# A change to a kernel

A Trainium2 kernel in raw Bass. Each change is traced through the code before it is run; then its result is given, and at the end why.

## The inputs

The reference program's inputs, by name, type and shape:

~~~text
x: float32 [3327, 256]
adj: float32 [3327, 3327]
L0_gnn_W: float32 [512, 256]
L0_gnn_a_w: float32 [256]
L0_gnn_a_b: float32 []
L0_gnn_fc_w: float32 [256, 256]
L0_gnn_fc_b: float32 [256]
L0_ffn_router_w: float32 [64, 256]
L0_ffn_w1: float32 [1024, 256]
L0_ffn_b1: float32 [1024]
L0_ffn_w2: float32 [256, 1024]
L0_ffn_b2: float32 [256]
L1_gnn_W_neigh: float32 [256, 256]
L1_gnn_b_neigh: float32 [256]
L1_gnn_W_self: float32 [256, 256]
L1_gnn_b_self: float32 [256]
L1_ffn_Wg: float32 [256, 8]
L1_ffn_bg: float32 [8]
L1_ffn_W1: float32 [8, 256, 1024]
L1_ffn_b1: float32 [8, 1024]
L1_ffn_W2: float32 [8, 512, 256]
L1_ffn_b2: float32 [8, 256]
~~~

## The kernel

This version passes the check below. Parts that the changes do not touch are left out, as marked.

~~~python
from contextlib import ExitStack
import concourse.bass as bass
from concourse import mybir
ALU = mybir.AluOpType
ACT = mybir.ActivationFunctionType
AX_X = mybir.AxisListType.X
F32 = mybir.dt.float32
F16 = mybir.dt.float16
BF16 = mybir.dt.bfloat16
F8 = mybir.dt.float8e4
I32 = mybir.dt.int32
ds = bass.ds
P = 128
N = 3327
T = -(-N // P)
NP = T * P
D = 256
KD = D // P
# ... lines 19 to 25 left out
def wait(eng, sem, value):
    if not (isinstance(value, int) and value <= 0):
        eng.wait_ge(sem, value)
# ... lines 29 to 50 left out
def settled(eng, passed, *waits):
    for sem, count in waits:
        wait(eng, sem, count)
    eng.sem_inc(passed, 1)
class RowNorm:
    def __init__(self, nc, ctx, make, name, stats):
        sb = lambda n: ctx.enter_context(nc.sbuf_tensor(f"{name}_{n}", [P, T], F32))
        self.nc, self.stats = nc, stats
        self.sum, self.mean, self.gap, self.gap2, self.m2, self.var_in, self.var, self.std, self.rstd = (
            sb(n) for n in ("sum", "mean", "gap", "gap2", "m2", "var_in", "var", "std", "rstd"))
# ... lines 61 to 66 left out
        step = Chain(dve, self.chain)
# ... lines 68 to 71 left out
        step.count = 3
# ... lines 73 to 76 left out
        step.count = 6
# ... lines 78 to 82 left out
    def normalise(self, h, rows, t):
        return self.nc.vector.tensor_scalar(h, rows, self.mean[:, ds(t, 1)], self.rstd[:, ds(t, 1)],
                                            ALU.subtract, ALU.mult)
class Chain:
    def __init__(self, eng, sem):
        self.eng, self.sem, self.count = eng, sem, 0
# ... lines 89 to 92 left out
def attention_scores(nc, t, dram):
    with ExitStack() as ctx:
        sb = lambda n, s, d=F32: ctx.enter_context(nc.sbuf_tensor(n, s, d))
        sem = semaphores(nc, ctx)
        X, H, S1, S2row, ident = t["X"], t["H"], t["S1"], t["S2row"], t["ident"]
# ... lines 98 to 100 left out
        ones = sb("ones", [P, P])
# ... lines 102 to 111 left out
        w_in, h_done, stats_done = sem("aw_in"), sem("a_h"), sem("a_stats")
# ... lines 113 to 115 left out
        block = ctx.enter_context(nc.Block())
# ... lines 117 to 119 left out
        def _(sp):
            for n, (a, b) in enumerate(XG):
                sp.dma_start(X[:, a:b, :], xv[:, a:b, :]).then_inc(x_in[n], 16)
            sp.dma_start(WT[:, :, :], dram["WT"].rearrange("(k p) n -> p k n", p=P)).then_inc(w_in, 16)
            sp.dma_start(awb[:, :, :], dram["awb"]).then_inc(w_in, 16)
            sp.dma_start(ab[:, :], dram["ab"]).then_inc(w_in, 16)
            sp.dma_start(ident[:, :], dram["ident"]).then_inc(w_in, 16)
            for n in range(len(XG)):
                sp.wait_ge(x_in[n], 16)
            sp.wait_ge(w_in, 64)
        @block.tensor
        def _(pe):
            pe.wait_ge(w_in, 64)
            for k in range(KD):
                mm = nc.tensor.matmul(psU[:, :], awb[:, k, :], WT[:, k, :], start=(k == 0), stop=(k == KD - 1))
            mm.then_inc(u_done, 1)
            pe.wait_ge(ones_set, 1)
            for n, (a, b) in enumerate(chunks):
                pe.wait_ge(diag_done, b)
                wait(pe, row_copied, n - 1)
                nc.tensor.matmul(psR[:, n % 2, 0:(b - a) * P], ones[:, :],
                                 diag[:, a:b, :].rearrange("p t j -> p (t j)"),
                                 start=True, stop=True).then_inc(row_done, 1)
        @block.scalar
        def _(act):
            act.wait_ge(u_done, 1)
            nc.scalar.copy(U[:, :], psU[:, :]).then_inc(u_copied, 1)
            norm.deviation(act)
            def tile_pair(i):
                for u in range(2):
                    act.wait_ge(h_done, i + u + 1)
                    nc.scalar.activation(H[:, i + u, 0:D], h[u][:, :], ACT.Copy, scale=H_SCALE).then_inc(hi_done, 1)
            pairs(act, tile_pair)
            for n, (a, b) in enumerate(chunks):
                act.wait_ge(row_done, n + 1)
                nc.scalar.copy(S2row[:, a * P:b * P], psR[:, n % 2, 0:(b - a) * P]).then_inc(row_copied, 1)
        @block.vector
        def _(dve):
            nc.vector.memset(ones[:, :], 1.0).then_inc(ones_set, 1)
            for n, (a, b) in enumerate(XG):
                dve.wait_ge(x_in[n], 16)
                for i in range(a, b):
                    nc.vector.bn_stats(t["stats"][:, i, :], X[:, i, :]).then_inc(stats_done, 1)
# ... lines 163 to 165 left out
            dve.wait_ge(w_in, 64)
            def tile_pair(i):
                for u in range(2):
                    wait(dve, s_done, 2 * (i + u) - 2)
                    wait(dve, lo_done, i + u - 1)
                    norm.normalise(h[u][:, :], X[:, i + u, :], i + u).then_inc(h_done, 1)
# ... lines 172 to 178 left out
                for u in range(2):
                    dve.wait_ge(hi_done, i + u + 1)
                    nc.vector.scalar_tensor_tensor(H[:, i + u, D:2 * D], h[u][:, :], H_SCALE, H[:, i + u, 0:D],
                                                   ALU.mult, ALU.subtract).then_inc(lo_done, 1)
# ... lines 183 to 191 left out
def graph_attention(nc, t, dram):
    with ExitStack() as ctx:
        sb = lambda n, s, d=F32: ctx.enter_context(nc.sbuf_tensor(n, s, d))
        sem = semaphores(nc, ctx)
        X, H, S1, S2row, ident, stats = t["X"], t["H"], t["S1"], t["S2row"], t["ident"], t["stats"]
# ... lines 197 to 216 left out
        ps = lambda n, s: ctx.enter_context(nc.psum_tensor(n, s, F32))
        psT = [ps(f"psT{u}", [P, 8 * P]) for u in range(2)]
# ... lines 219 to 226 stand in the diff
        straight_ready, sloped_ready = sem("b_straight"), sem("b_sloped")
        probs_ready, turned, hi_ready, lo_ready = (sem("b_probs"), sem("b_turned"),
# ... lines 229 to 232 left out
        block = ctx.enter_context(nc.Block())
        adjv = dram["adj"].rearrange("(t p) j -> t p j", p=P)
        slots = dram["slot_rows"].rearrange("(t s p) d -> t p s d", p=P, s=E1)
        FIRST, LAST, TOTAL = 4, T - 4, T + 3
        def live(t):
            return not isinstance(t, int) or 0 <= t < T
        @block.sync
        def _(sp):
            sp.dma_start(fcw[:, :, :], dram["fcw"].rearrange("(k p) n -> p k n", p=P)).then_inc(w_in, 16)
            sp.dma_start(fcb[:, :], dram["fcb"]).then_inc(w_in, 16)
            def load(t, u):
# ... lines 244 to 251 stand in the diff
            sp.wait_ge(zeroed, 16 * T)
        @block.gpsimd
        def _(pool):
            pool.wait_ge(w_in, 32)
            with pool.Fori(0, T) as i:
                nc.gpsimd.tensor_tensor(X[:, i, :], X[:, i, :], fcb[:, :], ALU.add).then_inc(biased, 1)
        @block.scalar
        def _(act):
# ... lines 260 to 297 left out
            act.wait_ge(pad_set, 4)
# ... lines 299 to 303 left out
            steps(act, iteration, FIRST, LAST, TOTAL)
# ... lines 305 to 311 stand in the diff
                settled(dve, mask_waits, (mask_ready, t + 1), (probs_ready, t - 1))
                nc.vector.tensor_tensor_reduce(score[u][:, 0:N], S2row[:, 0:N], bias[u][:, 0:N], 1.0, -2 * FAR,
                                               ALU.subtract, ALU.max, rowmax[u][:, :]).then_inc(masked_ready, 1)
            def shift(t, u):
                dve.wait_ge(masked_ready, t + 1)
                nc.vector.tensor_tensor(shifted[u][:, :], rowmax[u][:, :], S1[:, ds(t, 1)],
# ... lines 318 to 322 left out
            def exp_biases(t, u):
                dve.wait_ge(small, 2 * t + 2)
                nc.vector.tensor_tensor(straight[u][:, :], S1[:, ds(t, 1)], leaky[u][:, :],
                                        ALU.subtract).then_inc(shift_ready, 1)
                nc.vector.scalar_tensor_tensor(sloped[u][:, :], S1[:, ds(t, 1)], ALPHA, leaky[u][:, :], ALU.mult,
                                               ALU.subtract).then_inc(shift_ready, 1)
# ... lines 329 to 332 left out
            def lo(t, u, g):
                a, b = TG[g]
                dve.wait_ge(hi_ready, NG * t + g + 1)
                nc.vector.scalar_tensor_tensor(PTlo[u][:, a * P:b * P], psT[g % 2][:, 0:(b - a) * P], P_SCALE,
                                               PThi[u][:, a * P:b * P], ALU.mult, ALU.subtract).then_inc(lo_ready, 1)
            def invert_total(t, u):
                dve.wait_ge(probs_ready, t + 1)
                nc.vector.reciprocal(rtotal[:, ds(t, 1)], total[u][:, :]).then_inc(scale_ready, 1)
# ... lines 341 to 350 left out
            def add_projection(t):
                dve.wait_ge(biased, t + 1)
                dve.wait_ge(fc_ready, t + 1)
                nc.vector.tensor_tensor(X[:, t, :], psF[:, 0:D], X[:, t, :], ALU.add).then_inc(x_ready, 1)
            def row_stats(t):
                dve.wait_ge(x_ready, t + 1)
                nc.vector.bn_stats(stats[:, t, :], X[:, t, :]).then_inc(stats_done, 1)
# ... lines 358 to 392 left out
            dve.wait_ge(w_in, 32)
            steps(dve, iteration, FIRST, LAST, TOTAL)
        @block.tensor
        def _(pe):
            def turn(t, u, g):
# ... lines 398 to 401 left out
                wait(pe, lo_ready, NG * t + g - 1)
# ... lines 403 to 450 left out
def normalised_projection(nc, t, name, w_dram, width, out, bias=None, HT=None, H=None, after=None):
    with ExitStack() as ctx:
        make = semaphores(nc, ctx)
        sem = lambda n: make(f"{name}_{n}")
        X, ident = t["X"], t["ident"]
# ... lines 456 to 459 left out
        hT = [ctx.enter_context(nc.sbuf_tensor(f"{name}_hT{u}", [P, KD, P], F32)) for u in range(2)]
        psT = [ctx.enter_context(nc.psum_tensor(f"{name}_psT{u}", [P, 512], F32)) for u in range(2)]
        psO = [ctx.enter_context(nc.psum_tensor(f"{name}_psO{u}", [P, 512], F32)) for u in range(2)]
        w_in, turned, hT_ready, copied, projected, out_ready = (sem("w"), sem("turned"), sem("hT"), sem("copied"),
                                                                sem("projected"), sem("out"))
        hi_ready, lo_ready, bias_ready = sem("hi"), sem("lo"), sem("bias")
        if bias is not None:
            bias_sb = ctx.enter_context(nc.sbuf_tensor(name + "_bias", [P, 2, width], F32))
        block = ctx.enter_context(nc.Block())
        loads = 1 + len(bias or ())
        @block.sync
        def _(sp):
            sp.dma_start(W[:, :, :], w_dram.rearrange("(k p) n -> p k n", p=P)).then_inc(w_in, 16)
            if bias is not None:
                for n, b in enumerate(bias):
                    sp.dma_start(bias_sb[:, n, :], b).then_inc(w_in, 16)
            if after is not None:
                after(sp)
            sp.wait_ge(w_in, 16 * loads)
        @block.scalar
        def _(act):
            def tile_pair(i):
                for u in range(2):
                    if H is not None:
                        act.wait_ge(h_done, i + u + 1)
                        nc.scalar.activation(H[:, i + u, 0:D], h[u][:, :], ACT.Copy,
                                             scale=H_SCALE).then_inc(hi_ready, 1)
                    act.wait_ge(turned, i + u + 1)
                    wait(act, projected, i + u - 1)
                    nc.scalar.copy(hT[u][:, :, :].rearrange("p k n -> p (k n)"), psT[u][:, 0:D]).then_inc(hT_ready, 1)
                    if HT is not None:
                        nc.scalar.copy(HT[:, :, ds((i + u) * P, P)],
                                       psT[u][:, 0:D].rearrange("p (k n) -> p k n", k=KD)).then_inc(copied, 1)
            norm.deviation(act)
            pairs(act, tile_pair)
        @block.tensor
        def _(pe):
            def turn(t, u):
                pe.wait_ge(h_done, t + 1)
                wait(pe, copied if HT is not None else hT_ready, t - 1)
                for k in range(KD):
                    mm = nc.tensor.transpose(psT[u][:, k * P:(k + 1) * P], h[u][:, k * P:(k + 1) * P], ident[:, :])
                mm.then_inc(turned, 1)
            def iteration(t, u):
                if not isinstance(t, int) or t + 1 < T:
                    turn(t + 1, 1 - u)
                pe.wait_ge(hT_ready, t + 1)
                wait(pe, out_ready, t - 1)
                for k in range(KD):
                    mm = nc.tensor.matmul(psO[u][:, 0:width], hT[u][:, k, :], W[:, k, :], start=(k == 0),
                                          stop=(k == KD - 1))
                mm.then_inc(projected, 1)
            turn(0, 0)
            pe.wait_ge(w_in, 16 * loads)
            steps(pe, iteration, 2, T - 2, T)
        @block.vector
        def _(dve):
            def normalise(t, u):
                wait(dve, turned, t - 1)
                if H is not None:
                    wait(dve, lo_ready, t - 1)
                norm.normalise(h[u][:, :], X[:, t, :], t).then_inc(h_done, 1)
# ... lines 522 to 548 left out
class TopTwo:
    def __init__(self, nc, ctx, name, E):
        sb = lambda n, s, d=F32: ctx.enter_context(nc.sbuf_tensor(f"{name}_{n}", s, d))
        self.nc, self.E = nc, E
        self.descending = sb("descending", [P, E])
# ... lines 554 to 556 left out
        self.best = [sb(f"best{k}", [P, T]) for k in range(2)]
        self.one_hot = [sb(f"one_hot{k}", [P, T, E]) for k in range(2)]
    def steps(self, step, logits):
        nc, E, v = self.nc, self.E, self.nc.vector
        full = [P, T, E]
        for k in range(2):
            src = logits if k == 0 else self.rest
# ... lines 564 to 580 left out
E1 = 8
F1 = 512
KF = F1 // P
NS = (2 * NP - E1) // P + E1
SLOT_TILES = E1 * T
# ... lines 586 to 588 left out
def capacity_ffn(nc, t, dram):
    with ExitStack() as ctx:
        sb = lambda n, s, d=F32: ctx.enter_context(nc.sbuf_tensor(n, s, d))
        sem = semaphores(nc, ctx)
        X, HT, L = t["X"], t["HT"], t["L0"]
# ... lines 594 to 601 left out
        before = sb("before", [P, T, E0])
        sums = [sb(f"sums{k}", [P, T, E0]) for k in range(2)]
        tri = sb("tri", [P, P], F16)
        ones = sb("ones16", [P, P], F16)
        z, rz, e2, gate, held = (sb(n, [P, T]) for n in ("z", "rz", "e2", "gate", "held"))
        share = [sb(f"share{k}", [P, T]) for k in range(2)]
# ... lines 608 to 611 left out
        w1_in, w_in, r_in = sem("c_w1"), sem("c_w"), sem("c_r")
        hidden, active, y_done, y_copied = sem("c_hidden"), sem("c_active"), sem("c_y"), sem("c_ycp")
        chain, chosen_ready, counted, before_ready, exp_in, exp_out = (sem("c_chain"), sem("c_chosen"), sem("c_counted"),
                                                               sem("c_before"), sem("c_expin"), sem("c_expout"))
# ... lines 616 to 627 left out
        block = ctx.enter_context(nc.Block())
        W = T * E0 // RC
        @block.sync
        def _(sp):
            sp.dma_start(top.descending[:, :], dram["desc0"]).then_inc(r_in, 16)
            sp.dma_start(w1[:, :, :], dram["w1T"].rearrange("(k p) n -> p k n", p=P)).then_inc(w1_in, 16)
            sp.dma_start(b1[:, :], dram["b1c"]).then_inc(w1_in, 16)
            sp.dma_start(tri[:, :], dram["tri"]).then_inc(r_in, 16)
            sp.dma_start(ones[:, :], dram["ones"]).then_inc(r_in, 16)
            sp.dma_start(w2[:, :, :], dram["w2T"].rearrange("(k p) n -> p k n", p=P)).then_inc(w_in, 16)
            sp.dma_start(b2[:, :], dram["b2"]).then_inc(w_in, 16)
            def weights(e, u):
                if not isinstance(e, int) or e < E1:
                    wait(sp, parts_ready, e - 1)
                    sp.dma_start(stage[u][:, :], dram["eW1"][:, ds(e, 1), :].rearrange("p e n -> p (e n)")
                                 ).then_inc(stage_in[u], 16)
                if not isinstance(e, int) or e > 0:
                    sp.wait_ge(parts_ready, e)
                    sp.dma_start(dram["w1_parts"][:, ds(e - 1, 1), :].rearrange("p e n -> p (e n)"),
                                 parts[1 - u][:, :, :, :].rearrange("p k h n -> p (k h n)")
                                 ).then_inc(parts_stored[1 - u], 16)
            steps(sp, weights, 2, E1, E1 + 1)
            sp.wait_ge(r_in, 48)
            sp.wait_ge(w_in, 32)
            for u in range(2):
                sp.wait_ge(parts_stored[u], 8 * E1)
        @block.gpsimd
        def _(pool):
            def share_peak(e, u):
                settled(pool, peak_waits, (peak_ready, e + 1))
                pool.dma_start(dram["peaks"][ds(e, 1), :].rearrange("e p -> p e"), peak[u][:, :]).then_inc(peak_out, 16)
                settled(pool, peak_waits, (peak_out, 16 * (e + 1)))
                pool.dma_start(peaks[u][:, :], dram["peaks"][ds(e, 1), :].to_broadcast([P, P])).then_inc(peak_in[u], 16)
            steps(pool, share_peak, 2, E1, E1)
        @block.tensor
        def _(pe):
# ... lines 664 to 707 left out
        def _(act):
            def iteration(c, u):
                for m in range(MF):
                    act.wait_ge(hidden, MF * c + (m // 2 + 1) * 2)
                    if m == 0:
                        wait(act, y_done, 2 * (c - 1))
                    nc.scalar.activation(G[u][:, m, :], psH[m // 2 % 2][:, (m % 2) * CH:(m % 2 + 1) * CH], ACT.Gelu,
                                         bias=b1[:, m:m + 1]).then_inc(active, 1)
            def take(c):
                for s in range(2):
                    act.wait_ge(y_done, 2 * c + s + 1)
                    nc.scalar.copy(Y[:, c * 2 + s, :], psY[s][:, 0:D]).then_inc(y_copied, 1)
            act.wait_ge(w1_in, 32)
            iteration(0, 0)
            iteration(1, 1)
            take(0)
            act.wait_ge(exp_in, 1)
            nc.scalar.activation(top.rest[:, :, :], top.rest[:, :, :], ACT.Exp).then_inc(exp_out, 1)
            act.wait_ge(exp_in, 2)
            nc.scalar.activation(e2[:, :], held[:, :], ACT.Exp).then_inc(exp_out, 1)
            with act.Fori(2, NCH - 2, 2) as c:
                for u in range(2):
                    iteration(c + u, u)
                    take(c + u - 1)
            iteration(NCH - 1, (NCH - 1) % 2)
            take(NCH - 2)
            take(NCH - 1)
        @block.vector
        def _(dve):
            v = nc.vector
            step = Chain(dve, chain)
            full = [P, T, E0]
# ... lines 740 to 743 left out
            v.tensor_tensor(top.rest[:, :, :], L[:, :, :], wide(top.best[0][:, :], full),
                            ALU.subtract).then_inc(exp_in, 1)
            v.tensor_tensor(held[:, :], top.best[1][:, :], top.best[0][:, :], ALU.subtract).then_inc(exp_in, 1)
# ... lines 747 to 750 left out
            def split(e, u):
                dve.wait_ge(peak_in[u], 8 * (e - u) + 16)
                v.tensor_reduce(top_peak[:, :], peaks[u][:, :], AX_X, ALU.max).then_inc(scaled, 1)
# ... lines 754 to 764 left out
                rows = stage[u][:, :].rearrange("p (k n) -> p k n", k=KD)
                v.tensor_scalar(parts[u][:, :, 0, :], rows, w_scale[:, :], None, ALU.mult).then_inc(parts_hi, 1)
                dve.wait_ge(parts_hi, e + 1)
                v.scalar_tensor_tensor(parts[u][:, :, 1, :], rows, w_scale[:, :], parts[u][:, :, 0, :], ALU.mult,
                                       ALU.subtract).then_inc(parts_ready, 1)
# ... lines 770 to 797 left out
            def residual(i):
# ... lines 799 to 804 left out
                v.bn_stats(t["stats"][:, i, :], X[:, i, :]).then_inc(stats_done, 1)
            dve.wait_ge(w_in, 32)
# ... lines 807 to 822 left out
def mean_aggregation(nc, t, dram):
    with ExitStack() as ctx:
        sb = lambda n, s, d=F32: ctx.enter_context(nc.sbuf_tensor(n, s, d))
        sem = semaphores(nc, ctx)
        X, H, own, ident = t["X"], t["H"], t["own"], t["ident"]
# ... lines 828 to 833 left out
        agg = [sb(f"mean{u}", [P, D]) for u in range(2)]
        aggT = [sb(f"meanT{u}", [P, KD, P]) for u in range(2)]
        out = [sb(f"summed{u}", [P, D]) for u in range(2)]
        one_hot, best, slot_f, running = t["one_hot"], t["best"], t["slot_f"], t["running"]
        row_stats = [sb(f"row_stats{u}", [P, 6]) for u in range(2)]
        moments = sb("moments", [P, 2, 2])
        eps, std = sb("eps", [P, 1]), sb("std", [P, 2])
# ... lines 841 to 847 stand in the diff
        rank = sb("rank", [P, 2])
        placed = sb("placed", [P, 2, 2, E1])
        chosen = sb("chosen1", [P, 2, E1], F16)
        tri, ones = sb("tri1", [P, P], F16), t["ones"]
        slot_i = sb("slot_i", [P, 2, 2], I32)
# ... lines 853 to 858 left out
        w_in, half_ready, ones_set = sem("d_w"), sem("d_half"), sem("d_ones")
# ... lines 860 to 864 left out
        h_ready, h_turned, hT_ready, logits_done = sem("d_h"), sem("d_h_turned"), sem("d_hT"), sem("d_logits")
        logits_taken, chain, chosen_ready, counted = (sem("d_taken"), sem("d_chain"), sem("d_chosen"), sem("d_counted"))
        placed_ready = sem("d_placed")
        counts_taken, rows_ready, scatter_waits, scattered = (sem("d_counts_taken"), sem("d_rows"),
                                                              sem("d_scatter_waits"), sem("d_scattered"))
        block = ctx.enter_context(nc.Block())
        adjv = dram["adjT"]
        FIRST, LAST, TOTAL = 6, T, T + 6
        def live(t):
            return not isinstance(t, int) or 0 <= t < T
        @block.sync
# ... lines 876 to 882 stand in the diff
                    if not (isinstance(i, int) and i + u < 2):
                        wait(sp, half_ready, i + u - 1)
                        sp.dma_start(adjf[u][:, :], adjv[i + u, :, :]).then_inc(adj_in[u], 16)
                if with_weights:
                    flat = t["W1"][:, :, :, :, :].rearrange("p e k h n -> p (e k h n)")
                    part = KD * 2 * 2 * F1
                    sp.dma_start(flat[:, ds(i * (part // 2), part)],
                                 dram["w1_parts"].rearrange("p e n -> p (e n)")[:, ds(i * (part // 2), part)]
                                 ).then_inc(W1_in, 16)
            load_pair(0, True)
            with sp.Fori(2, 2 * E1 - 1, 2) as i:
# ... lines 894 to 900 stand in the diff
            def half(t, u):
# ... lines 902 to 927 left out
        def _(pe):
# ... lines 929 to 951 left out
            def turn_rows(i):
                pe.wait_ge(h_ready, i + 2)
# ... lines 954 to 976 left out
            def body(i):
# ... lines 978 to 989 left out
                if live(i - 4):
# ... lines 991 to 997 stand in the diff
        def _(dve):
            v = nc.vector
# ... lines 1000 to 1006 stand in the diff
                dve.wait_ge(deg_ready, t + 1)
# ... lines 1008 to 1012 left out
            def residual(t, u):
                dve.wait_ge(proj_ready, t + 1)
                wait(dve, x_ready, t - 1)
                v.tensor_tensor(out[u][:, :], psF[u][:, 0:D], own[:, t, :], ALU.add).then_inc(out_ready, 1)
# ... lines 1017 to 1023 stand in the diff
                    settled(dve, moment_waits, (x_ready, i + u + 1), (moments_ready, i))
                    v.bn_stats(row_stats[u][:, :], X[:, i + u, :]).then_inc(stats_done, 1)
                for u in range(2):
                    settled(dve, moment_waits, (stats_done, i + u + 1), (rstd_ready, 2 * i))
                    v.bn_aggr(moments[:, u, :], row_stats[u][:, :]).then_inc(moments_ready, 1)
                dve.wait_ge(moments_ready, i + 2)
                v.tensor_copy(mean[:, ds(i, 2)], moments[:, :, 0]).then_inc(rstd_ready, 2)
                dve.wait_ge(std_ready, i + 2)
                v.reciprocal(rstd[:, ds(i, 2)], std[:, :]).then_inc(rstd_ready, 2)
# ... lines 1033 to 1039 stand in the diff
                done = [0]
                def step(instruction):
                    done[0] += 1
                    instruction.then_inc(chain, 1)
                    dve.wait_ge(chain, at + done[0])
                pair = [P, 2, E1]
                dve.wait_ge(logits_done, i + 2)
                v.tensor_tensor(logits[:, :, :].rearrange("p u e -> p (u e)"), psR[:, 0:2 * E1],
                                bg[:, :, :].rearrange("p u e -> p (u e)"), ALU.add).then_inc(logits_taken, 2)
                dve.wait_ge(logits_taken, i + 2)
                for k in range(2):
                    src = (logits, rest)[k]
# ... lines 1052 to 1066 left out
                v.tensor_tensor(chosen[:, :, :], one_hot[:, 0, ds(i, 2), :], one_hot[:, 1, ds(i, 2), :],
                                ALU.add).then_inc(chosen_ready, 1)
# ... lines 1069 to 1075 stand in the diff
                v.tensor_tensor(running[:, :], running[:, :], chosen[:, 0, :], ALU.add).then_inc(placed_ready, 1)
                dve.wait_ge(placed_ready, 3 * i + 2)
                v.tensor_tensor(running[:, :], running[:, :], chosen[:, 1, :], ALU.add).then_inc(counts_taken, 2)
                for k in range(2):
                    v.tensor_tensor(placed[:, k, :, :], place[:, :, :], one_hot[:, k, ds(i, 2), :],
                                    ALU.mult).then_inc(placed_ready, 1)
                dve.wait_ge(placed_ready, 3 * i + 4)
                for k in range(2):
                    v.tensor_reduce(slot_f[:, k, ds(i, 2)], placed[:, k, :, :], AX_X, ALU.add).then_inc(placed_ready, 1)
                dve.wait_ge(placed_ready, 3 * i + 6)
                v.tensor_copy(slot_i[:, :, :], slot_f[:, :, ds(i, 2)]).then_inc(rows_ready, 2)
# ... lines 1087 to 1099 left out
                    write_slots(i - 6)
            tile_pairs(dve, body, FIRST, LAST, TOTAL)
# ... lines 1102 to 1111 stand in the diff
            with pool.Fori(2, T - 1, 2) as i:
                body(i)
            pool.wait_ge(scattered, 16 * 2 * T)
def expert_ffn(nc, t, dram):
    with ExitStack() as ctx:
        sb = lambda n, s, d=F32: ctx.enter_context(nc.sbuf_tensor(n, s, d))
# ... lines 1118 to 1137 stand in the diff
        silu = [sb(f"silu{u}", [P, F1]) for u in range(2)]
        act_sb = [sb(f"act{u}", [P, F1]) for u in range(2)]
        actT = [sb(f"actT{u}", [P, KF, P]) for u in range(2)]
        ys = [sb(f"ys{u}", [P, D]) for u in range(2)]
        ps = lambda n, w: ctx.enter_context(nc.psum_tensor(n, [P, w], F32))
        psH = [ps(f"ePsH{u}", 2 * F1) for u in range(2)]
        psX, psA = ps("ePsX", 512), ps("ePsA", 512)
        psY = [ps(f"ePsY{u}", 512) for u in range(2)]
# ... lines 1146 to 1152 stand in the diff
        c_in, chain, total_ready, tables_ready = sem("f_in"), sem("f_chain"), sem("f_total"), sem("f_tables")
# ... lines 1154 to 1160 stand in the diff
        def tile_expert(eng, s):
# ... lines 1162 to 1183 stand in the diff
        @block.tensor
        def _(pe):
            def turn_rows(s, u):
                pe.wait_ge(x_in[u], 8 * (s - u) + 16)
                wait(pe, lo_ready, s)
                for k in range(KD):
                    mm = nc.tensor.transpose(psX[:, k * P:(k + 1) * P], xs[u][:, k * P:(k + 1) * P], ident[:, :])
                mm.then_inc(x_turned, 1)
            def iteration(s, u):
                if live(s):
                    e = tile_expert(pe, s)
                    pe.wait_ge(lo_ready, s + 1)
# ... lines 1196 to 1202 left out
                    mm.then_inc(h_ready, 1)
# ... lines 1204 to 1212 left out
                if live(s - 2):
# ... lines 1214 to 1217 left out
                    wait(pe, ys_ready, s - 3)
# ... lines 1219 to 1228 left out
        def _(act):
            def rows_back(s, u):
                act.wait_ge(x_turned, s + 1)
                wait(act, h_ready, s - 1)
                nc.scalar.activation(xT_hi[u][:, :, :].rearrange("p k n -> p (k n)"), psX[:, 0:D], ACT.Copy,
                                     scale=H_SCALE).then_inc(hi_ready, 1)
            def iteration(s, u):
# ... lines 1236 to 1240 left out
                    nc.scalar.copy(actT[1 - u][:, :, :].rearrange("p k n -> p (k n)"), psA[:, :]).then_inc(actT_ready, 1)
                if live(s):
# ... lines 1243 to 1249 stand in the diff
            act.wait_ge(gap_ready, 1)
            nc.scalar.activation(grown[:, :], gap[:, :], ACT.Exp).then_inc(grown_ready, 1)
# ... lines 1252 to 1255 left out
        @block.vector
        def _(dve):
# ... lines 1258 to 1263 stand in the diff
                                       ALU.subtract).then_inc(lo_ready, 1)
            def iteration(s, u):
                if live(s):
                    e = tile_expert(dve, s)
                    dve.wait_ge(h_ready, s + 1)
# ... lines 1269 to 1277 left out
                if live(s - 2):
                    e = tile_expert(dve, s - 2)
                    dve.wait_ge(y_ready, s - 1)
                    if isinstance(s, int) and s == 2:
# ... lines 1282 to 1291 stand in the diff
            step(v.tensor_reduce(tiles[:, :], over[:, :, :], AX_X, ALU.add))
            step(v.tensor_copy(ends[0][:, :], tiles[:, :]))
# ... lines 1294 to 1304 left out
            step(v.tensor_tensor(passed[:, :, :], passed[:, :, :],
                                 move[:, :].unsqueeze(1).to_broadcast([P, NS, E1]), ALU.mult))
            step(v.tensor_reduce(shift[:, :], passed[:, :, :], AX_X, ALU.add))
            step(v.tensor_tensor(shift[:, :], shift[:, :], tile_f[:, :], ALU.add))
            step(v.tensor_scalar(shift[:, :], shift[:, :], float(SLOT_TILES - 1), None, ALU.min))
            v.tensor_copy(source[:, :], shift[:, :]).then_inc(tables_ready, 1)
            dve.wait_ge(tables_ready, 2)
# ... lines 1312 to 1325 stand in the diff
            step(v.tensor_tensor(share[1][:, :], grown[:, :], share[0][:, :], ALU.mult))
# ... lines 1327 to 1351 stand in the diff
                    if k == 0:
                        dve.wait_ge(added, n + 1)
        @block.sync
        def _(sp):
            for n in range(T):
                sp.wait_ge(done, n + 1)
                rows = min(P, N - n * P)
                sp.dma_start(out[n * P:n * P + rows, :], X[0:rows, n, :]).then_inc(stored, 16)
            sp.wait_ge(stored, 16 * T)
def gnn_program(nc, dram, out):
    with ExitStack() as ctx:
        sb = lambda n, s, d=F32: ctx.enter_context(nc.sbuf_tensor(n, s, d))
        t = {"X": sb("X", [P, T, D]), "ident": sb("ident", [P, P]), "stats": sb("stats", [P, T, 6])}
        with ExitStack() as att:
            t["H"] = att.enter_context(nc.sbuf_tensor("H", [P, T, 2 * D], F16))
            sa = lambda n, s, d=F32: att.enter_context(nc.sbuf_tensor(n, s, d))
            t["S1"] = sa("S1", [P, T])
            t["S2row"] = sa("S2row", [P, NP])
# ... lines 1370 to 1372 left out
        with ExitStack() as ffn:
            t["HT"] = ffn.enter_context(nc.sbuf_tensor("HT", [P, KD, NP], F32))
# ... lines 1375 to 1381 stand in the diff
        t["slot_f"] = sb("slot_f", [P, 2, T])
        t["running"] = sb("running", [P, E1], F16)
        t["ones"] = sb("ones1", [P, P], F16)
        t["W1_in"] = ctx.enter_context(nc.semaphore("W1_in"))
        t["adj_in"] = [ctx.enter_context(nc.semaphore(f"adjT_in{u}")) for u in range(2)]
        with ExitStack() as experts:
            t["W1"] = experts.enter_context(nc.sbuf_tensor("W1", [P, E1, KD, 2, 2 * F1], F16))
            with ExitStack() as agg:
                t["H"] = agg.enter_context(nc.sbuf_tensor("H2", [P, T, 2 * D + 2], F16))
                t["own"] = agg.enter_context(nc.sbuf_tensor("own", [P, T, D], F32))
# ... lines 1392 to 1395 left out
                normalised_projection(nc, t, "self", dram["WsT"], D, t["own"], bias=(dram["b_self"], dram["b_neigh"]),
                                      H=t["H"], after=first_tiles)
# ... lines 1398 to 1400 left out
def kernel(**inputs):
# ... lines 1402 to 1405 left out
    full = lambda v, shape: np.ascontiguousarray(np.broadcast_to(v, shape))
# ... lines 1407 to 1409 left out
    arrays = {
# ... lines 1411 to 1424 left out
        "b1c": flip(a["L0_ffn_b1"].reshape(MF, P)),
        "b2": full(a["L0_ffn_b2"], (P, D)),
# ... lines 1427 to 1429 left out
        "Wg": a["L1_ffn_Wg"],
# ... lines 1431 to 1437 stand in the diff
        "eW1": np.ascontiguousarray(a["L1_ffn_W1"].reshape(E1, KD, P, 2 * F1).transpose(2, 0, 1, 3)
                                    ).reshape(P, E1, KD * 2 * F1),
        "eW2": np.ascontiguousarray(a["L1_ffn_W2"].reshape(E1, KF, P, D).transpose(2, 0, 1, 3)),
        "eb1": full(a["L1_ffn_b1"], (P, E1, 2 * F1)),
        "eb2": full(a["L1_ffn_b2"], (P, E1, D)),
        "b_self": full(a["L1_gnn_b_self"], (P, D)),
        "b_neigh": full(a["L1_gnn_b_neigh"], (P, D)),
    }
# ... lines 1446 to 1453 stand in the diff
    gnn_program(nc, dram, out)
    r = run_bass_kernel_spmd(nc, [{k + "_dram": v for k, v in arrays.items()}], core_ids=[0])
    return r.results[0]["out_dram"]
~~~

## The check

Each version is built for the chip and then run in the instruction-level simulator with its race detector on. The run must end, and the outputs must be finite and agree with the reference within bounds. A version can fail by a data race, a semaphore race, a deadlock, NaN or inf, wrong values, a read of memory that it has not written, or a refusal by the build. The simulator fills memory that was never written with NaN and refuses most reads of bytes that still belong to an earlier tile.

## Change 1, to the kernel above

~~~diff
--- before.py
+++ after.py
@@ -219,8 +219,8 @@
         acc = [ps(f"acc{u}", [P, 2 * D]) for u in range(2)]
         psA = ps("psA", [P, 512])
         psF = ps("psF", [P, 512])
-        zero = sb("zero", [P, D])
-        zeroed = sem("b_zeroed")
+        blank = sb("blank", [P, D + 1])
+        zeroed, spare_in = sem("b_zeroed"), sem("b_spare")
         adj_in = [sem(f"b_adj{u}") for u in range(2)]
         w_in, pad_set, mask_waits = sem("b_w"), sem("b_pad"), sem("b_mask_waits")
         mask_ready, masked_ready, small, shift_ready = sem("b_mask"), sem("b_masked"), sem("b_small"), sem("b_shift")
@@ -244,8 +244,10 @@
                 if live(t):
                     wait(sp, mask_ready, t - 1)
                     sp.dma_start(adjf[u][:, :], adjv[t, :, :]).then_inc(adj_in[u], 16)
-                    sp.dma_start(slots[t, :, :, :], zero[:, :].unsqueeze(1).to_broadcast([P, E1, D])
+                    sp.dma_start(slots[t, :, :, :], blank[:, :].unsqueeze(1).to_broadcast([P, E1, D + 1])
                                  ).then_inc(zeroed, 16)
+            sp.dma_start(blank[:, D:D + 1], dram["spare"]).then_inc(spare_in, 16)
+            sp.wait_ge(spare_in, 16)
             sp.wait_ge(pad_set, 4)
             steps(sp, load, FIRST, LAST, T)
             sp.wait_ge(w_in, 32)
@@ -305,7 +307,7 @@
         @block.vector
         def _(dve):
             nc.vector.memset(big[:, :], FAR).then_inc(pad_set, 1)
-            nc.vector.memset(zero[:, :], 0.0).then_inc(pad_set, 1)
+            nc.vector.memset(blank[:, 0:D], 0.0).then_inc(pad_set, 1)
             for u in range(2):
                 nc.vector.memset(probs[u][:, N:NP], 0.0).then_inc(pad_set, 1)
             def masked(t, u):
@@ -841,7 +843,8 @@
         mean, rstd = sb("mean_all", [P, T]), sb("rstd_all", [P, T])
         h = [sb(f"h_r{u}", [P, D]) for u in range(2)]
         hT = sb("hT_r", [P, 2, KD, P])
-        rows = [sb(f"rows{u}", [P, D]) for u in range(2)]
+        rows = [sb(f"rows{u}", [P, 2, D + 1]) for u in range(2)]
+        places = sb("places", [P, T, 2])
         Wg, bg = sb("Wg", [P, KD, E1]), sb("bg", [P, 2, E1])
         descending, region = sb("descending", [P, 2, E1]), sb("region", [P, 2, E1])
         logits, score, rest, place = (sb(n, [P, 2, E1]) for n in ("logits", "score", "rest", "place"))
@@ -876,7 +879,8 @@
         def _(sp):
             sp.dma_start(Wn[:, :, :], dram["WnT"].rearrange("(k p) n -> p k n", p=P)).then_inc(w_in, 16)
             sp.dma_start(Wg[:, :, :], dram["Wg"].rearrange("(k p) n -> p k n", p=P)).then_inc(w_in, 16)
-            for to, name in ((bg, "bg"), (descending, "desc1"), (region, "region"), (tri, "tri"), (ones, "ones")):
+            for to, name in ((bg, "bg"), (descending, "desc1"), (region, "region"), (tri, "tri"), (ones, "ones"),
+                             (places, "places")):
                 sp.dma_start(to[...], dram[name]).then_inc(w_in, 16)
             def load_pair(i, with_weights):
                 for u in range(2):
@@ -894,7 +898,7 @@
                 load_pair(i, True)
             with sp.Fori(2 * E1, T - 1, 2) as i:
                 load_pair(i, False)
-            sp.wait_ge(w_in, 16 * 7)
+            sp.wait_ge(w_in, 16 * 8)
             sp.wait_ge(W1_in, 16 * E1)
         @block.scalar
         def _(act):
@@ -991,7 +995,7 @@
                     route(i - 4)
                 if live(i - 6):
                     count(i - 6)
-            pe.wait_ge(w_in, 16 * 7)
+            pe.wait_ge(w_in, 16 * 8)
             pe.wait_ge(ones_set, 3)
             tile_pairs(pe, body, FIRST, LAST, TOTAL)
         @block.vector
@@ -1000,7 +1004,7 @@
             v.memset(eps[:, :], EPS).then_inc(ones_set, 1)
             v.memset(H[:, :, D:D + 1], 1.0).then_inc(ones_set, 1)
             v.memset(running[:, :], 0.0).then_inc(ones_set, 1)
-            dve.wait_ge(w_in, 16 * 7)
+            dve.wait_ge(w_in, 16 * 8)
             def aggregate(t, u):
                 dve.wait_ge(acc_ready, t + 1)
                 v.tensor_scalar(degree[u][:, :], acc[u][:, D:D + 1], EPS, None, ALU.add).then_inc(deg_ready, 1)
@@ -1017,7 +1021,7 @@
                 dve.wait_ge(out_ready, t + 1)
                 v.scalar_tensor_tensor(X[:, t, :], out[u][:, :], 0.0, X[:, t, :], ALU.max, ALU.add).then_inc(x_ready, 1)
             def normalise(to, t):
-                return v.tensor_scalar(to[:, :], X[:, t, :], mean[:, ds(t, 1)], rstd[:, ds(t, 1)], ALU.subtract,
+                return v.tensor_scalar(to, X[:, t, :], mean[:, ds(t, 1)], rstd[:, ds(t, 1)], ALU.subtract,
                                        ALU.mult)
             def row_norm(i):
                 for u in range(2):
@@ -1033,7 +1037,7 @@
                 dve.wait_ge(rstd_ready, 2 * i + 4)
                 wait(dve, h_turned, i)
                 for u in range(2):
-                    normalise(h[u], i + u).then_inc(h_ready, 1)
+                    normalise(h[u][:, :], i + u).then_inc(h_ready, 1)
             STEPS = 10
             def two_best(i):
                 at = i * (STEPS // 2)
@@ -1069,7 +1073,9 @@
             def write_slots(i):
                 wait(dve, scattered, 32 * i)
                 for u in range(2):
-                    normalise(rows[u], i + u).then_inc(rows_ready, 1)
+                    for k in range(2):
+                        normalise(rows[u][:, k, 0:D], i + u).then_inc(rows_ready, 1)
+                    v.tensor_copy(rows[u][:, :, D], places[:, i + u, :]).then_inc(rows_ready, 1)
                 dve.wait_ge(counted, i + 2)
                 v.tensor_tensor(place[:, :, :].rearrange("p u e -> p (u e)"), psR[:, 2 * E1:4 * E1],
                                 region[:, :, :].rearrange("p u e -> p (u e)"), ALU.add).then_inc(placed_ready, 1)
@@ -1102,10 +1108,10 @@
         @block.gpsimd
         def _(pool):
             def body(i):
-                settled(pool, scatter_waits, (rows_ready, 2 * i + 4))
+                settled(pool, scatter_waits, (rows_ready, 4 * i + 8))
                 for k in range(2):
                     for u in range(2):
-                        pool.indirect_dma_start(out=dram["slot_rows"], in_=rows[u][:, :], in_offset=None,
+                        pool.indirect_dma_start(out=dram["slot_rows"], in_=rows[u][:, k, :], in_offset=None,
                                                 out_offset=bass.IndirectOffsetOnAxis(ap=slot_i[:, k, u:u + 1], axis=0)
                                                 ).then_inc(scattered, 16)
             body(0)
@@ -1118,20 +1124,19 @@
         sem = semaphores(nc, ctx)
         W1, ident, ones = t["W1"], t["ident"], t["ones"]
         W2 = sb("W2", [P, E1, KF, D])
-        one_hot, best, slot_f, slots, share = t["one_hot"], t["best"], t["slot_f"], t["slots"], t["share"]
+        best, share = t["best"], t["share"]
         expert, source = sb("expert", [P, NS], I32), sb("source", [P, NS], I32)
         limits, over = sb("limits", [P, E1, T]), sb("over", [P, E1, T])
         tile_no, passed = sb("tile_no", [P, NS, E1]), sb("passed", [P, NS, E1])
         tile_f, expert_f, shift = (sb(n, [P, NS]) for n in ("tile_f", "expert_f", "shift"))
-        totals, tiles, move, base = (sb(n, [P, E1]) for n in ("totals", "tiles", "move", "base"))
+        totals, tiles, move = (sb(n, [P, E1]) for n in ("totals", "tiles", "move"))
         ends = [sb(f"ends{k}", [P, E1]) for k in range(2)]
-        region = sb("region_e", [P, E1])
-        moved = sb("moved", [P, T, E1])
-        offset = sb("offset", [P, T])
+        kept = sb("kept", [P, NS])
+        place = [sb(f"place{u}", [P, 1], I32) for u in range(2)]
         gap, grown, denominator = sb("gap", [P, T]), sb("odds", [P, T]), sb("denominator", [P, T])
         b1 = sb("eb1", [P, E1, 2 * F1])
         b2 = sb("eb2", [P, E1, D])
-        xs = [sb(f"xs{u}", [P, D]) for u in range(2)]
+        xs = [sb(f"xs{u}", [P, D + 1]) for u in range(2)]
         xT_hi = [sb(f"xT_hi{u}", [P, KD, P], F16) for u in range(2)]
         xT_lo = [sb(f"xT_lo{u}", [P, KD, P], F16) for u in range(2)]
         hb = [sb(f"hb{u}", [P, 2 * F1]) for u in range(2)]
@@ -1146,7 +1151,7 @@
         b_in, b2_in = sem("f_b"), sem("f_b2")
         x_in = [sem(f"f_x{u}") for u in range(2)]
         stored = [sem(f"f_stored{u}") for u in range(2)]
-        lo_ready = sem("f_lo")
+        lo_ready, place_kept, place_ready = sem("f_lo"), sem("f_kept"), sem("f_place")
         x_turned, hi_ready, h_ready, hb_ready, silu_ready, act_ready = (sem("f_xt"), sem("f_xT"), sem("f_h"), sem("f_hb"),
                                                                         sem("f_silu"), sem("f_act"))
         a_turned, actT_ready, y_ready, ys_ready = sem("f_at"), sem("f_aT"), sem("f_y"), sem("f_ys")
@@ -1154,7 +1159,6 @@
         gap_ready, grown_ready, W2_in, store_waits = (sem("f_gap"), sem("f_grown"), sem("f_W2"), sem("f_store_waits"))
         block = ctx.enter_context(nc.Block())
         src = dram["slot_rows"].rearrange("(s p) d -> s p d", p=P)
-        dst = dram["slot_out"].rearrange("(s p) d -> s p d", p=P)
         FIRST, LAST, TOTAL = 4, NS - 3 + (NS - 1) % 2, NS + 3
         def live(s):
             return not isinstance(s, int) or 0 <= s < NS
@@ -1162,22 +1166,25 @@
             return eng.value_load(expert[0:1, ds(s, 1)], min_val=0, max_val=E1 - 1)
         @block.sync
         def _(sp):
-            for to, name in ((limits, "limits"), (tile_no, "tile_no"), (region, "region_e"), (tile_f, "tile_f")):
+            for to, name in ((limits, "limits"), (tile_no, "tile_no"), (tile_f, "tile_f")):
                 sp.dma_start(to[...], dram[name]).then_inc(c_in, 16)
             sp.dma_start(b1[:, :, :], dram["eb1"]).then_inc(b_in, 16)
             sp.wait_ge(tables_ready, 2)
             def load(s, u):
                 row_tile = sp.value_load(source[0:1, ds(s, 1)], min_val=0, max_val=SLOT_TILES - 1)
                 wait(sp, x_turned, s - 1)
+                wait(sp, place_kept, s - 1)
                 sp.dma_start(xs[u][:, :], src[ds(row_tile, 1), :, :].rearrange("s p d -> p (s d)")
                              ).then_inc(x_in[u], 16)
             steps(sp, load, 2, NS - 1, NS)
-            sp.wait_ge(c_in, 64)
+            sp.wait_ge(c_in, 48)
         @block.gpsimd
         def _(pool):
             def store(s, u):
-                settled(pool, store_waits, (ys_ready, s + 1))
-                pool.dma_start(dst[s, :, :], ys[u][:, :]).then_inc(stored[u], 16)
+                settled(pool, store_waits, (ys_ready, s + 1), (place_ready, s + 1))
+                pool.indirect_dma_start(out=dram["results"], in_=ys[u][:, :], in_offset=None,
+                                        out_offset=bass.IndirectOffsetOnAxis(ap=place[u][:, 0:1], axis=0)
+                                        ).then_inc(stored[u], 16)
             steps(pool, store, 2, NS - 1, NS)
             for u in range(2):
                 pool.wait_ge(stored[u], 16 * ((NS + 1 - u) // 2))
@@ -1243,7 +1250,7 @@
                     act.wait_ge(hb_ready, s + 1)
                     wait(act, act_ready, s - 1)
                     nc.scalar.activation(silu[u][:, :], hb[u][:, 0:F1], ACT.Silu).then_inc(silu_ready, 1)
-            act.wait_ge(c_in, 64)
+            act.wait_ge(c_in, 48)
             act.wait_ge(b_in, 16)
             act.dma_start(W2[:, :, :, :], dram["eW2"]).then_inc(W2_in, 16)
             act.dma_start(b2[:, :, :], dram["eb2"]).then_inc(b2_in, 16)
@@ -1258,6 +1265,7 @@
             v = nc.vector
             def rows_lo(s, u):
                 dve.wait_ge(hi_ready, s + 1)
+                v.tensor_copy(kept[:, ds(s, 1)], xs[u][:, D:D + 1]).then_inc(place_kept, 1)
                 wait(dve, h_ready, s - 1)
                 v.scalar_tensor_tensor(xT_lo[u][:, :, :].rearrange("p k n -> p (k n)"), psX[:, 0:D], H_SCALE,
                                        xT_hi[u][:, :, :].rearrange("p k n -> p (k n)"), ALU.mult,
@@ -1282,10 +1290,12 @@
                         dve.wait_ge(b2_in, 16)
                     if live(s - 4):
                         dve.wait_ge(stored[u], 8 * (s - 4 - u) + 16)
+                    dve.wait_ge(place_kept, s - 1)
+                    v.tensor_copy(place[u][:, :], kept[:, ds(s - 2, 1)]).then_inc(place_ready, 1)
                     v.tensor_tensor(ys[u][:, :], psY[u][:, 0:D], b2[:, e, :], ALU.add).then_inc(ys_ready, 1)
             step = Chain(dve, chain)
             v.tensor_tensor(gap[:, :], best[:, 1, :], best[:, 0, :], ALU.subtract).then_inc(gap_ready, 1)
-            dve.wait_ge(c_in, 64)
+            dve.wait_ge(c_in, 48)
             dve.wait_ge(total_ready, 1)
             step(v.tensor_copy(totals[:, :], psY[0][:, 0:E1]))
             step(v.tensor_tensor(over[:, :, :], wide(totals[:, :], [P, E1, T]), limits[:, :, :], ALU.is_gt))
@@ -1312,14 +1322,6 @@
             rows_lo(0, 0)
             dve.wait_ge(b_in, 16)
             steps(dve, iteration, FIRST, LAST, TOTAL)
-            step(v.tensor_tensor(base[:, :], a[:, :], tiles[:, :], ALU.subtract))
-            step(v.scalar_tensor_tensor(base[:, :], base[:, :], float(P), region[:, :], ALU.mult, ALU.subtract))
-            for k in range(2):
-                step(v.tensor_tensor(moved[:, :, :], one_hot[:, k, :, :],
-                                     base[:, :].unsqueeze(1).to_broadcast([P, T, E1]), ALU.mult))
-                step(v.tensor_reduce(offset[:, :], moved[:, :, :], AX_X, ALU.add))
-                step(v.tensor_tensor(offset[:, :], offset[:, :], slot_f[:, k, :], ALU.add))
-                step(v.tensor_copy(slots[k][:, :], offset[:, :]))
             dve.wait_ge(grown_ready, 1)
             step(v.tensor_scalar(denominator[:, :], grown[:, :], 1.0, None, ALU.add))
             step(v.reciprocal(share[0][:, :], denominator[:, :]))
@@ -1327,25 +1329,23 @@
 def combine_and_store(nc, t, dram, out):
     with ExitStack() as ctx:
         sem = semaphores(nc, ctx)
-        X, slots, share = t["X"], t["slots"], t["share"]
+        X, share = t["X"], t["share"]
         results = ctx.enter_context(nc.sbuf_tensor("results", [P, T, 2, D], F32))
         groups = [(n, min(n + 4, T)) for n in range(0, T, 4)]
         fetched = [sem(f"g_fetched{n}") for n in range(len(groups))]
         added, done, stored = sem("g_added"), sem("g_done"), sem("g_stored")
         block = ctx.enter_context(nc.Block())
-        @block.gpsimd
-        def _(pool):
-            for n in range(T):
+        @block.scalar
+        def _(act):
+            src = dram["results"][0:2 * NP, :].rearrange("(k t p) d -> k p t d", k=2, p=P)
+            for n, (a, b) in enumerate(groups):
                 for k in range(2):
-                    pool.indirect_dma_start(out=results[:, n, k, :], in_=dram["slot_out"], out_offset=None,
-                                            in_offset=bass.IndirectOffsetOnAxis(ap=slots[k][:, n:n + 1], axis=0)
-                                            ).then_inc(fetched[n // 4], 16)
+                    act.dma_start(results[:, a:b, k, :], src[k, :, a:b, :]).then_inc(fetched[n], 16)
         @block.vector
         def _(dve):
             for n in range(T):
                 if n % 4 == 0:
-                    a, b = groups[n // 4]
-                    dve.wait_ge(fetched[n // 4], 32 * (b - a))
+                    dve.wait_ge(fetched[n // 4], 32)
                 for k in range(2):
                     nc.vector.scalar_tensor_tensor(X[:, n, :], results[:, n, k, :], share[k][:, n:n + 1], X[:, n, :],
                                                    ALU.mult, ALU.add).then_inc(added if k == 0 else done, 1)
@@ -1375,7 +1375,6 @@
             t["L0"] = ffn.enter_context(nc.sbuf_tensor("L0", [P, T, E0], F32))
             normalised_projection(nc, t, "r0p", dram["rwT"], E0, t["L0"], HT=t["HT"])
             capacity_ffn(nc, t, dram)
-        t["slots"] = [sb(f"slots{k}", [P, T], I32) for k in range(2)]
         t["share"] = [sb(f"part{k}", [P, T]) for k in range(2)]
         t["one_hot"] = sb("one_hot", [P, 2, T, E1])
         t["best"] = sb("best", [P, 2, T])
@@ -1431,7 +1430,8 @@
         "bg": full(a["L1_ffn_bg"], (P, 2, E1)),
         "desc1": full(np.arange(E1, 0, -1, dtype=np.float32), (P, 2, E1)),
         "region": full(NP * np.arange(E1, dtype=np.float32), (P, 2, E1)),
-        "region_e": full(NP * np.arange(E1, dtype=np.float32), (P, E1)),
+        "spare": np.arange(2 * NP, 2 * NP + P, dtype=np.float32).reshape(P, 1),
+        "places": np.ascontiguousarray(np.arange(2 * NP, dtype=np.float32).reshape(2, T, P).transpose(2, 1, 0)),
         "tile_f": full(np.arange(NS, dtype=np.float32), (P, NS)),
         "limits": full(P * np.arange(T, dtype=np.float32), (P, E1, T)),
         "tile_no": full(np.arange(NS, dtype=np.float32)[:, None], (P, NS, E1)),
@@ -1446,8 +1446,8 @@
     nc = bacc.Bacc("TRN2", target_bir_lowering=False, num_devices=1)
     dram = {k: nc.dram_tensor(k + "_dram", v.shape, mybir.dt.from_np(v.dtype), kind="ExternalInput").ap()
             for k, v in arrays.items()}
-    for name, tiles in (("slot_rows", SLOT_TILES), ("slot_out", NS)):
-        dram[name] = nc.dram_tensor(name, (tiles * P, D), F32, kind="Internal").ap()
+    dram["slot_rows"] = nc.dram_tensor("slot_rows", (SLOT_TILES * P, D + 1), F32, kind="Internal").ap()
+    dram["results"] = nc.dram_tensor("results_dram", (2 * NP + P, D), F32, kind="Internal").ap()
     dram["w1_parts"] = nc.dram_tensor("w1_parts", (P, E1, KD * 2 * 2 * F1), F16, kind="Internal").ap()
     dram["peaks"] = nc.dram_tensor("peaks", (E1, P), F32, kind="Internal").ap()
     out = nc.dram_tensor("out_dram", (N, D), F32, kind="ExternalOutput").ap()
~~~

### Trace

1. Hunks, in order.
- 219: `zero` becomes `blank` [P, 257]; new semaphore `spare_in`.
- 244: slot fill is 257 wide; DMA of `spare` into column D.
- 305: memset covers `blank[:, 0:D]`.
- 841: `rows[u]` [P, 2, 257]; new `places`.
- 876 to 1000: eighth `w_in` load; three waits go to 128.
- 1017, 1033: `normalise` takes an access pattern.
- 1069: three writes per `rows[u]`, each incrementing `rows_ready`.
- 1102: pool waits `4 * i + 8`; scatters `rows[u][:, k, :]`.
- 1118 to 1154: `kept`, `place[u]`, `xs` 257 wide, `place_kept`, `place_ready`; `dst` removed.
- 1162: three `c_in` loads; SP waits `place_kept`; store becomes an indirect scatter.
- 1243: `c_in` 48.
- 1258: copy `xs[u][:, D]` into `kept`.
- 1282: copy `kept` into `place[u]`; `c_in` 48.
- 1312: slot computation removed.
- 1327: gather replaced by plain ACT DMAs.
- 1375 to 1446: `slots` removed; new DRAM arrays and shapes.

2. Constants: T = 26, NP = 3328, NS = (6656 - 8) // 128 + 8 = 59, SLOT_TILES = 208.

3. `blank`. Column 256 is written by SP and closed by `sp.wait_ge(spare_in, 16)`. Columns 0 to 255 come from the DVE memset, one of four `pad_set` increments (big, blank, two probs), matched by `sp.wait_ge(pad_set, 4)`. The two writers touch disjoint bytes. Both waits precede `steps(sp, load, ...)`. The DMA of one element per partition has source [128, 1], four bytes per descriptor; the Trainium skill does not say that such a shape is refused. `slots` row index (t·8+s)·128+p carries spare value 6656+p, so any aligned tile of 128 rows has distinct spare values. `sp.wait_ge(zeroed, 16 * T)` finishes the fill.

4. `w_in` in mean_aggregation: Wn, Wg and six named loads make 8 × 16 = 128. SP, PE and DVE wait for 128, the full count. ACT's lines 902 to 927 are left out, so a wait there cannot be checked. `places` is read by DVE only, after `dve.wait_ge(w_in, 16 * 8)`.

5. `rows_ready`. One `write_slots(i)` adds 2 × 3 + 2 = 8. i = 0 ends at 8 = 4·0+8; i = 2 at 16 = 4·2+8; i = 12 at 56; i = 24 at 104 = 4·24+8. Can the next pair's increments meet the wait? `wait(dve, scattered, 32 * i)` holds pair i until all 4 DMAs of each earlier pair land: i = 2 needs 64. That line also protects `rows` and `slot_i` against overwriting. The column copy writes element 256 of each k, disjoint from the normalise outputs. `places[p, t, k]` = k·3328 + t·128 + p, range 0 to 6655.

6. `c_in`: three loads, 48, waited by SP, ACT and DVE. PE's prologue (1219 to 1228) is left out; the removed `region_e` had its only printed reader in the removed block.

7. Copy into `kept`. It reads `xs[u][:, 256]`, written by the SP DMA. Order: PE `wait_ge(x_in[u], 8 * (s - u) + 16)`, transposes, `x_turned`; ACT waits `x_turned >= s + 1`, increments `hi_ready`; DVE waits `hi_ready >= s + 1`. s = 58, u = 0: 480 = 30 loads. The read is ordered through that chain. Overwrite: load s waits `place_kept >= s - 1`, copies 0 to s-2 complete, and s-2 last read `xs[u]`. Cycle? Copy s-2 needs load s-2, the turn and `rows_back` of s-2 and, ahead of them on the engines, work of earlier tiles, so none of it waits for load s.

8. Copy into `place[u]`. `dve.wait_ge(place_kept, s - 1)` covers column s-2: s = 2 needs 1; s = 60 needs 59, the total. Overwrite against the scatter of tile s-4, which reads `place[u]` as offsets: `dve.wait_ge(stored[u], 8 * (s - 4 - u) + 16)` stands before the copy; s = 4, u = 0 gives 16, s = 60 gives 464 = 29 stores. Tiles 0 and 1 are first writes. Pool waits `place_ready >= s + 1`. The fp32 to int32 copy has values up to 6783, exact, both operands in SBUF.

9. Scatter into `results`. Real rows go to distinct rows 0 to 6655; each (token, k) sits in one slot. Unfilled slot rows go to 6656+p, unique within one DMA and below 6784. Across DMAs the spare rows repeat. Question: do two scatters with spare rows overlap unordered? Store s waits `ys_ready` and `place_ready` at s+1. DVE produced those after `stored[u]` for tile s-2, same parity. Nothing names `stored[1 - u]` for tile s-1. Indirect route: y of tile s comes from PE, which waits `ys_ready`; DVE in the iteration for tile s-1 waited for tile s-3 only. So store s follows completion of stores up to s-2, never s-1. Store 0 and store 1 are therefore already unordered. The Trainium skill, "DMA: Bandwidth & Descriptors", states that two DMAs on one queue are not ordered in their writes, and only the completion semaphore orders them.

10. Do adjacent tiles share a spare row? 59 tiles hold 7552 rows against 6656 real ones, so at least 896 rows are spare. The used tiles number between 52 and 59. Trailing unused tiles read a source clamped by `float(SLOT_TILES - 1)`; lines 1294 to 1304 that form `move` are left out. Tile 207 is the last tile of expert 7's region, blank unless that expert takes over 3200 rows. With two or more trailing tiles, consecutive stores both write rows 6656 to 6783. With about 832 rows per expert, each takes about 7 tiles, about 56 in all, leaving about 3 trailing tiles; the partial last tile of expert 7 also neighbours the first trailing one and shares its upper spare rows. Two adjacent DMAs then write the same DRAM bytes with no semaphore between them. If the detector instead counts the whole `results` tensor as the footprint of an indirect write, stores 0 and 1 conflict; against that, the four scatters per pair into `slot_rows` in step 5 write distinct rows without mutual waits.

11. Removed block at 1312: only `step` waits on `chain` go; the count is kept by `Chain`, so later steps renumber. `share` steps keep `grown_ready`.

12. Combine. Groups: 7, the last (24, 26). Two DMAs per `fetched[n]`, wait 32, the full count. Source rows 0 to 6655 are all written, and pool's final waits `stored[0]` 480, `stored[1]` 464 end the stores. Index (k t p) matches `places`.

13. Space: mean_aggregation grows about 2.3 KiB per partition (rows 2048 to 4112 bytes, places 208, slots less 208: corrected, about 2.1 KiB). The total cannot be formed from the printed lines.

14. Weighing. Counts close in steps 3 to 8 and 12, and values should be right since spare rows are never read. The open fault is step 10: adjacent scatters of opposite parity writing rows 6656 onward with no ordering, dependent on the routing but very likely. A space refusal ranks lower, unverifiable. The forecast is a write-write data race on `results`.

Verdict before the run: it fails with a data race (chance of passing: 40 in 100).

### Result

The version failed with a data race.

~~~text
RaceCondition: Single-core race (core 0)
WRITE(results_dram) without proper synchronization with prior op WRITE(results_dram) that updates f_stored0 to 448, but this WRITE only waited on f_stored0 >= 432 since its last clear or decrement (224 increments before that are not counted). Both are SDMA packets (numbered per (queue, engine) ring, over the whole run, in the order their producers registered them): prior is packet #122 on SWDGE queue 0 (qPoolDynamic) engine 8; current is packet #123 on SWDGE queue 0 (qPoolDynamic) engine 8: same ring (engine 8), but no packet from #122 up to (not including) #123 carries DMB or WB, and a bit on [cut]
Prior Instruction I-5593 :  PL DMACopy out=[dt.float32@results_dram_set:[[256, 6784], [1, 256]]] in=[dt.float32@ys0_set:[[256, 128], [1, 256]], dt.int32@place0_set:[[1, 128], [1, 1]], R[Pool_last_index_5591]] queue=qPoolDynamic mode=Copy oob_is_err=True cce_op=AluOpType.bypass single_packet=False ant_dge_precooked=False  update:S[f_stored0]+=16
Current Instruction I-5601 :  PL DMACopy out=[dt.float32@results_dram_set:[[256, 6784], [1, 256]]] in=[dt.float32@ys1_set:[[256, 128], [1, 256]], dt.int32@place1_set:[[1, 128], [1, 1]], R[Pool_last_index_5599]] queue=qPoolDynamic mode=Copy oob_is_err=True cce_op=AluOpType.bypass single_packet=False ant_dge_precooked=False  update:S[f_stored1]+=16
Prior Instruction Traceback:
  File 
~~~

## Trying a fix

Steps 9 and 10 found this. Prior I-5593 is the store of tile 54 (`f_stored0` to 448); current I-5601 is tile 55, ordered only behind 432, tile 52. The message is cut after "a bit on". The pool must wait for store s-1, because trailing tiles repeat spare rows.

~~~diff
--- before.py
+++ after.py
@@ -1182,5 +1182,5 @@
         def _(pool):
             def store(s, u):
-                settled(pool, store_waits, (ys_ready, s + 1), (place_ready, s + 1))
+                settled(pool, store_waits, (ys_ready, s + 1), (place_ready, s + 1), (stored[1 - u], 8 * (s + u)))
                 pool.indirect_dma_start(out=dram["results"], in_=ys[u][:, :], in_offset=None,
                                         out_offset=bass.IndirectOffsetOnAxis(ap=place[u][:, 0:1], axis=0)
~~~

The added count is 0 at s = 0 and is skipped, 16 at s = 1, 440 + 8 = 448 at s = 55 and 464 at s = 58, each the full total through tile s-1. Every store then follows its predecessor. The next increment of that semaphore comes after the wait in pool order, and tile s-1 needs nothing from store s, so no cycle forms. No space is added. A fault in `combine_and_store` could still be hidden, yet its counts close. Chance of passing: 88 in 100.

The patched version passed the check.

The run confirms that a wait for `stored[1 - u]` clears the report; the patched version was not run on a chip. It cures the fault for the check, giving up overlap between adjacent stores, even where tiles share no row. "The pool must wait for store s-1" is too strong: separate spare rows for the stores of odd `s` would also serve, since store s already follows store s-2. "trailing tiles repeat spare rows" guesses at the left-out lines that form `move`.

## Why change 1 failed

The Trainium skill, "DMA: Bandwidth & Descriptors", gives the rule: of two DMAs on one queue or engine, the later write is not ordered after the earlier one; the wait for the full completion count orders them. Before the change each store wrote its own tile, `dst[s, :, :]`, so no two stores met. The combine reads only `[0:2 * NP, :]`, so a collision in spare rows leaves the output untouched.

On a chip. Only the checker objects to this; by the code and the pages no harm to the result on a chip follows (not run).

The trace in hindsight. Steps 9 and 10 decided it, and their finding holds: no wait names `stored[1 - u]` for tile s-1, and spare rows repeat. Step 13 miscounts slightly, since its own terms sum to 2064 bytes, about 2.0 KiB and not 2.1. Step 10 rested on the left-out lines forming `move` and on a guess of "about 56" used tiles; a race this late among the 59 stores fits that loosely but does not confirm it. The doubt over a whole-tensor footprint is likely settled against: stores 0 and 1 were equally unordered, yet the report came far later. The space doubt of step 13 is settled, since the build ran, and the patched version keeps those buffers. Steps 4 and 6 left unseen ACT and PE waits open; the patched version leaves them unchanged and passes.

To carry over. When a store with one destination per tile becomes an indirect scatter with shared dump rows for padding, check every pair of DMAs that can be in flight: with two buffers, the per-buffer completion semaphores order tile s after s-2 only, so where s and s-1 can write the same row they need a wait or an explicit drain that orders them, or separate dump rows.
